# A change to a kernel

A Trainium2 kernel in raw Bass. Each change is traced through the code before it is run; then its result is given, and at the end why.

## The inputs

The reference program's inputs, by name, type and shape:

~~~text
x: float32 [6250, 64]
src: int32 [206250]
dst: int32 [206250]
edge_type_8: int32 [206250]
edge_weight: float32 [206250]
L0_gnn_conv_W: float32 [4, 64, 64]
L0_gnn_conv_b: float32 [4, 64]
L0_gnn_att_W: float32 [4, 1, 128]
L0_gnn_conv_nw: float32 [4, 64]
L0_gnn_conv_nb: float32 [4, 64]
L0_gnn_hid_W: float32 [4, 64, 64]
L0_gnn_hid_b: float32 [4, 64]
L0_gnn_hid_nw: float32 [4, 64]
L0_gnn_hid_nb: float32 [4, 64]
L1_gnn_head_w: float32 [64]
L1_gnn_head_b: float32 [1]
L1_gnn_tail_w: float32 [64]
L1_gnn_tail_b: float32 [1]
L1_gnn_rel_w: float32 [8]
L2_gnn_W1_root: float32 [64, 64]
L2_gnn_W1_rel: float32 [64, 64]
L2_gnn_b1: float32 [64]
L2_gnn_W2_root: float32 [64, 64]
L2_gnn_W2_rel: float32 [64, 64]
L2_gnn_b2: float32 [64]
~~~

## The kernel

This version passes the check below. Parts that the changes do not touch are left out, as marked.

~~~python
from contextlib import ExitStack
import concourse.bass as bass
from concourse import mybir
F32 = mybir.dt.float32
BF16 = mybir.dt.bfloat16
U8 = mybir.dt.uint8
FP8 = mybir.dt.float8e4
I32 = mybir.dt.int32
U16 = mybir.dt.uint16
ALU = mybir.AluOpType
ACT = mybir.ActivationFunctionType
AX = mybir.AxisListType.X
P = 128
N = 6250
F = 64
E = 206250
NB = -(-N // P)
NP = NB * P
LAST = N - (NB - 1) * P
TT = -(-E // P)
TF = 1620
EP = P * TF
LAYERS = 4
# ... lines 24 to 28 left out
NBK = CH // PB
TC = 108
LO = 112
H1 = 7
H2 = 8
HI = H1 * H2
BELOW = -2.0 ** 126
MID = 40
WIN = P
KC = 64
NCHUNK = TT * P // KC
NREC = EP // KC
KCOL = -(-NREC // P)
NRB = 74
NDB = NRB // 2
UC = 8
GU = KC // UC
HC = 2 * UC
HS = P // HC
PART = 4
EVERY = PART // 4
MIXED = (NB - 1) // PART * EVERY + 1
NWT = -(-NDB // 4)
NOROW = 100.0
# ... lines 53 to 58 left out
CAP = 1.0e38
SATURATED = 6.0e37
LEAST = 1.0e-37
# ... lines 62 to 65 left out
PARTS = [(0, 14), (14, 28), (28, 40), (40, NB)]
# ... lines 67 to 71 left out
def gnn(nc, x_in, src, dst, etype, eweight, conv_W, conv_b, att_W, conv_nw, conv_nb, hid_W, hid_b, hid_nw, hid_nb,
        head_w, head_b, tail_w, tail_b, rel_w, W1_root, W1_rel, b1, W2_root, W2_rel, b2, out):
    with ExitStack() as ctx:
        def sb(name, shape, dt=F32):
            return ctx.enter_context(nc.sbuf_tensor(name, shape, dt))
        def sem(name):
            return ctx.enter_context(nc.semaphore(name))
        def dram(name, shape, dt=F32):
            return nc.dram_tensor(name, shape, dt, kind="Internal").ap()
        src_pad = dram("src_pad", (EP,), I32)
        dst_pad = dram("dst_pad", (EP,), I32)
        ety_pad = dram("ety_pad", (EP,), I32)
        ew_pad = dram("ew_pad", (EP,))
        digit_rows = dram("digit_rows", (3, TF, P), U8)
# ... lines 86 to 91 stand in the diff
        lo_d = dram("lo_d", (EP,), U8)
        hi_d = dram("hi_d", (EP,), U8)
        d16_d = dram("d16_d", (EP,), U16)
        rec_d = dram("rec_d", (NREC, 4 * KC), U8)
        adj_d = dram("adj_d", (NRB, P, NB * P), U8)
        cw_d = dram("cw_d", (2, NDB, P, 5 * P), BF16)
        pads = [(src_pad, src), (dst_pad, dst), (ety_pad, etype), (ew_pad, eweight)]
        space = sb("space", [P, 41276])
        X = sb("X", [P, NB, F])
        V = sb("V", [P, NB, F])
        arena = space[:, 0:19360]
        flats = space[:, 19360:22600].rearrange("p (a t) -> p a t", a=2)
        cont = space[:, 22600:24220]
        reset = space[:, 24220:25840]
        U = space[:, 25840:34988]
        xT = space[:, 34988:41276]
        ident = sb("ident", [P, P])
# ... lines 109 to 113 left out
        ends = sb("ends", [P, NB], I32)
# ... lines 115 to 122 left out
        gath = sb("gath", [P, NB])
        small = sb("small", [P, 6, NB])
        lastc = sb("lastc", [P, 1])
        row_a = sb("row_a", [1, P])
        row_b = sb("row_b", [1, P + 1])
        rowc = sb("rowc", [1, 4, P])
# ... lines 129 to 150 left out
        half_rec = sb("half_rec", [P, NRB], I32)
# ... lines 152 to 156 left out
        VF = V[:, :, :].rearrange("p j f -> p (j f)")
        SQ = flats[:, :, :].rearrange("p a t -> p (a t)")[:, 0:NB * F].rearrange("p (j f) -> p j f", f=F)
        peF, zF = flats[:, 0, :], flats[:, 1, :]
        junk = VF[:, 1400:1400 + TF]
        relF = reset[:, :]
        def view(at, n, dt=F32):
            v = arena[:, at:at + n]
            return v if dt == F32 else v.bitcast(dt)
        at = 0
# ... lines 166 to 168 left out
        at = 4 * TF
# ... lines 170 to 179 left out
        assert at + TT + OR * CH * P // 4 <= 19360 and at + 3 * (TF // TC) * P <= 19360
        recs = view(3456, NRB * KC)
        lo_row = view(8192, NRB * KC // 2, BF16)
# ... lines 183 to 189 stand in the diff
        ohlo = space[:, at:at + HC * P].bitcast(BF16).rearrange("p (r s a e) -> p r s a e", r=2, a=P, e=2); at += HC * P
        ohhi = space[:, at:at + HC * NB].bitcast(BF16).rearrange("p (r s a e) -> p r s a e", r=2, a=NB, e=2); at += HC * NB
# ... lines 192 to 205 stand in the diff
        adj8 = view(at, 2 * NB * P // 4, U8).rearrange("p (h x) -> p h x", h=2); at += 2 * NB * P // 4
        adjb = view(at, 2 * NB * P // 2, BF16).rearrange("p (h x) -> p h x", h=2); at += 2 * NB * P // 2
# ... lines 208 to 215 left out
        def share(at, n, dt=F32):
            v = U[:, at:at + n]
            return v if dt == F32 else v.bitcast(dt)
# ... lines 219 to 225 left out
        d16 = share(6780 + TF // 2, TF // 2, U16)
        keylo = share(6780, KCOL * P // 2, BF16).rearrange("p (k a) -> p k a", a=P)
        keyhi = share(1920, KCOL * NRB // 2, BF16).rearrange("p (k a) -> p k a", a=NRB)
        at = 1920 + KCOL * NRB // 2
# ... lines 230 to 235 stand in the diff
        onesc = share(at, NRB); at += NRB
        run = share(at, 4 * NRB).rearrange("p (s b) -> p s b", s=4); at += 4 * NRB
        assert at <= 3840
        rec8 = recs.bitcast(U8).rearrange("p (b e) -> p b e", e=4 * KC)
        rec_lo, rec_hi = rec8[:, :, 0:KC], rec8[:, :, KC:2 * KC]
        rec_dst = recs.bitcast(U16).rearrange("p (b e) -> p b e", e=2 * KC)[:, :, KC:2 * KC]
        psum = ctx.enter_context(nc.psum_tensor("psum", [P, 8, 512], F32))
        pb = [psum[:, i, :] for i in range(8)]
# ... lines 244 to 264 left out
        last_ready = sem("last_ready"); row_psum = sem("row_psum"); crow_ready = sem("crow_ready")
        col_psum = sem("col_psum")
        logit_ready = sem("logit_ready"); exp_ready = sem("exp_ready")
        scan_ready = sem("scan_ready"); scan_stored = sem("scan_stored"); ends_gathered = [sem(f"ends_gathered{g}") for g in range(len(PARTS))]
# ... lines 269 to 274 left out
        at_psum = sem("at_psum"); at_read = sem("at_read")
        enc_ready = sem("enc_ready"); enc_stored = sem("enc_stored"); rec_stored = sem("rec_stored")
        keyz = sem("keyz"); key_loaded = sem("key_loaded"); key_onehot = sem("key_onehot"); key_psum = sem("key_psum")
        key_present = sem("key_present"); run_psum = sem("run_psum"); slot_ready = sem("slot_ready"); slot_psum = sem("slot_psum")
# ... lines 279 to 286 stand in the diff
        spot_ready = sem("spot_ready"); spotted = sem("spotted"); summed = sem("summed"); half_summed = sem("half_summed")
        adj_stored = [sem("adj_stored0"), sem("adj_stored1")]
# ... lines 289 to 300 left out
        def _(sp):
            sp.wait_ge(padz, 2)
            for k, (pad, full) in enumerate(pads):
# ... lines 304 to 308 left out
                elif k == 3:
                    sp.dma_start(pad[E:EP].rearrange("(a b) -> a b", a=10), fill.bitcast(F32)).then_inc(padded, 16)
                else:
                    sp.dma_start(pad[E:EP].rearrange("(a b) -> a b", a=10), fill).then_inc(padded, 16)
# ... lines 313 to 396 left out
            def scan_out(n, tile):
                sp.wait_ge(scan_ready, n + 1)
                sp.dma_start(scans_d.rearrange("(p t) a -> p (t a)", t=TF), tile).then_inc(scan_stored, 16)
            for k in range(LAYERS):
# ... lines 401 to 405 left out
                if k == 0:
                    sp.wait_ge(slot_ready, 1)
                    with nc.allow_non_contiguous_dma(reason="columns of halves of blocks"):
                        for table, halves in ((slot_rec, half_rec), (slot_dst, half_dst)):
                            for b in range(2):
                                for w in range(2):
                                    sp.dma_start(halves[KC * b:KC * b + KC, w:NRB:2], table[KC * w:KC * w + KC, b:NRB:2]).then_inc(half_moved, 16)
                if k == 1:
                    sp.wait_ge(code_read, CODES)
                    for n in range(2):
                        for which, tile in ((0, loT), (1, hiT)):
                            sp.dma_start(cw_d[n, :, :, which * P:(which + 1) * P].rearrange("d p x -> p d x"),
                                         tile.rearrange("p (d x) -> p d x", x=P)).then_inc(codes_stored, 16)
                if k == 2:
                    sp.wait_ge(w_kept, 1)
                    sp.dma_start(cw_d[1, :, :, 2 * P:5 * P].rearrange("d p x -> p d x"),
                                 w_keep.rearrange("p (d t) k c -> p d (t k c)", d=NDB)).then_inc(w_stored, 16)
                    sp.wait_ge(w_stored, 16)
                    sp.dma_start(etyI, ety_pad.rearrange("(p t) -> p t", t=TF)).then_inc(ety_loaded, 16)
# ... lines 425 to 430 left out
            sp.dma_start(xin[0:LAST, NB - 1, :], tail).then_inc(x_back, 16)
            sp.wait_ge(x_ready, 2 * LAYERS + 2)
# ... lines 433 to 457 stand in the diff
                        sp.wait_ge(adj_made, i * (4 * GU) + (2 * h + b + 1) * GU)
                        sp.sem_inc(sp_ok, 1)
                        at = slice(4 * i + 2 * h + b, 4 * i + 2 * h + b + 1) if isinstance(i, int) else bass.ds(i * 4 + (2 * h + b), 1)
                        sp.dma_start(adj_d[at].rearrange("b p x -> (b p) x"), adj[:, b, :, :].rearrange("p a s -> p (a s)")).then_inc(adj_stored[b], 16)
                if more:
# ... lines 463 to 469 stand in the diff
                        pair(n, i, h)
                pair(n, NDB // 2 - 1, 0)
# ... lines 472 to 478 stand in the diff
                    if n == 0:
# ... lines 480 to 485 left out
                with sp.Fori(1, NRB // 2) as i:
                    for h in range(2):
# ... lines 488 to 490 left out
                        sp.dma_start(adj8[:, h, :], adj_d[bass.ds(i * 2 + h, 1)].rearrange("b p x -> (b p) x")).then_inc(adj_loaded[h], 16)
# ... lines 492 to 497 left out
            sp.dma_start(V[:, :, :], x_d.rearrange("(j p) f -> p j f", p=P)).then_inc(x_back, 16)
# ... lines 499 to 506 left out
        def _(pool):
# ... lines 508 to 527 left out
            def scatter_heads(n):
# ... lines 529 to 531 left out
                for j in range(HI):
                    nc.gpsimd.indirect_dma_start(out=heads_d, out_offset=bass.IndirectOffsetOnAxis(ap=heads_at[0:LO, j:j + 1], axis=0),
                                                 in_=spread[0:LO, j:j + 1], in_offset=None).then_inc(heads_done, 16)
            def gather_ends(n, stored):
                pool.wait_ge(scan_stored, 16 * stored)
                for g, (lo, hi) in enumerate(PARTS):
                    for j in range(lo, hi):
                        nc.gpsimd.indirect_dma_start(out=gath[:, j:j + 1], out_offset=None, in_=scans_d,
                                                     in_offset=bass.IndirectOffsetOnAxis(ap=ends[:, j:j + 1], axis=0)).then_inc(ends_gathered[g], 16)
            def gather_chunks(out, table, each, lo=0, hi=NRB):
                for b in range(lo, hi):
                    nc.gpsimd.indirect_dma_start(out=out[:, b * each:(b + 1) * each], out_offset=None, in_=table,
                                                 in_offset=bass.IndirectOffsetOnAxis(ap=half_rec[:, b:b + 1], axis=0)).then_inc(
                                                     rec_rows if table is rec_d else weight_rows[b // 8], 16)
# ... lines 546 to 549 left out
            for k in range(LAYERS):
# ... lines 551 to 559 left out
                    records(0, NRB // 2)
# ... lines 561 to 569 stand in the diff
            nc.gpsimd.memset(xT[F:F + 1, :], 1.0).then_inc(ones_back, 1)
        @block.scalar
        def _(act):
            act.wait_ge(memz, 3)
            for c in range(TF // TC):
                act.wait_ge(low_psum, c + 1)
                nc.scalar.copy(srcR[:, c * P:(c + 1) * P], tb[c % 2][0:TC, 0:P]).then_inc(low_copied, 1)
            for g in range(4):
                act.wait_ge(bb_psum, g + 1)
                nc.scalar.copy(base_bc[:, g * (TT // 4):(g + 1) * (TT // 4)], pb[g][:, 0:TT // 4]).then_inc(bb_copied, 1)
            turned = [0]
            def copy_xt(lo, hi):
                for j in range(lo, hi, 4):
# ... lines 583 to 585 left out
                    nc.scalar.copy(xT[0:F, j * P:j * P + n], tb[(turned[0] - 1) % 2][0:F, 0:n]).then_inc(xt_copied, 1)
# ... lines 587 to 589 left out
            for j in range(NB):
                if j >= 1:
                    act.wait_ge(counted, j)
                nc.scalar.activation(signs, base_bc, ACT.Sign, bias=gath[:, j:j + 1], scale=-1.0,
                                     accum_out=small[:, 0, j:j + 1]).then_inc(counted, 1)
            act.wait_ge(rp_copied, 1)
            nc.scalar.dma_start(rowptr_d[0:NP].rearrange("(j p) -> j p", p=P), rowbox[0:NB, 0, :]).then_inc(rp_stored, 16)
# ... lines 597 to 642 left out
            nc.scalar.activation(peF, peF, ACT.Exp).then_inc(exp_ready, 1)
            def pair(n, i, h, unit=True, mix=True, put=True):
                D = i * 2 + (n * NDB + h)
                fixed = isinstance(i, int)
                for k in range(2 * GU):
                    b, c = k // GU, (k % GU) * UC
                    if unit:
                        u = i * (4 * GU) + (n * NDB * 2 * GU + h * 2 * GU + k + 1)
                        if n == 0:
                            if k % GU == 0 and not (fixed and i == 0 and h == 0):
                                act.wait_ge(adj_stored[b], i * 32 + 16 * h)
                            act.wait_ge(adj_psum, u)
                            nc.scalar.copy(adj[:, b, :, :].rearrange("p a (w s) -> p w a s", w=2)[:, :, :, c:c + UC],
                                           psum[:, 0:2, 0:UC * NB].rearrange("p w (s a) -> p w a s", a=NB)).then_inc(adj_made, 1)
                        act.wait_ge(wgt_psum, u)
                        if k == 0 and (n or not fixed or 2 * i + h > 1):
                            act.wait_ge(mixed, D - 1)
                        nc.scalar.copy(A[:, h, :, b * P:(b + 1) * P].rearrange("p a (w s) -> p w a s", w=2)[:, :, :, c:c + UC],
# ... lines 661 to 669 stand in the diff
                            act.wait_ge(slot_rows, D - 1)
                        act.wait_ge(mixed, D)
                        nc.scalar.copy(rowT[:, 1 - h, :], pb[6][:, 0:2 * P]).then_inc(rowt_ready, 1)
            def weighted_sum(n):
                pair(n, 0, 0, mix=False, put=False)
                pair(n, 0, 1, put=False)
                with act.Fori(1, NDB // 2) as i:
                    for h in range(2):
                        pair(n, i, h)
# ... lines 679 to 687 stand in the diff
                if before >= 2 or n:
                    act.wait_ge(applied, q * 4 + (n * NRB + r - 1))
                if load:
                    act.wait_ge(adj_loaded[r % 2], q * 32 + 16 * (n * (NRB // 2) + r // 2 + 1))
                    nc.scalar.copy(adjb[:, r % 2, 0:HALF], adj8[:, r % 2, 0:HALF]).then_inc(cast_act, 1)
# ... lines 693 to 709 left out
        def _(pe):
            pe.wait_ge(identz, 2)
            pe.wait_ge(loaded, 16 * NLOAD)
            for l in range(LAYERS):
                mm = nc.tensor.matmul(pb[4][0:F + 1, 2 * l:2 * l + 2], convw[:, l, :], attw[:, l, :], start=True, stop=True)
            for l in range(LAYERS):
                mm = nc.tensor.transpose(pb[5][0:F + 1, l * F:(l + 1) * F], hidw[:, l, :], ident[0:F, 0:F])
            for l in range(2):
                mm = nc.tensor.transpose(pb[5][0:F + 1, (LAYERS + l) * F:(LAYERS + l + 1) * F], rootw[:, l, :], ident[0:F, 0:F])
# ... lines 719 to 847 left out
            def products(n, weights, more):
                for g in range(NMG):
                    if g >= 6:
                        pe.wait_ge(mm_read, n * NMG + g - 5)
                    for j in range(8 * g, min(8 * g + 8, NB)):
                        o = pb[g % 6][:, (j - 8 * g) * F:(j - 8 * g + 1) * F]
                        nc.tensor.matmul(o, xT[0:F + 1, j * P:(j + 1) * P], weights, start=True, stop=False)
                        mm = nc.tensor.matmul(o, acc[0:F, j * P:(j + 1) * P], more, start=False, stop=True)
                    mm.then_inc(mm_psum, 1)
            def slots():
                pe.wait_ge(key_onehot, 1)
                for k in range(KCOL):
                    mm = nc.tensor.matmul(pb[5][:, 0:NRB], keylo[:, k, :], keyhi[:, k, :], start=(k == 0), stop=(k == KCOL - 1))
                mm.then_inc(key_psum, 1)
# ... lines 862 to 866 left out
            def codes():
                pe.wait_ge(lo_rows, 1)
                pe.wait_ge(hi_rows, 1)
                for g in range(CODES):
                    if g >= 4:
                        pe.wait_ge(code_read, g - 3)
                    row = lo_row if g % 2 == 0 else hi_row
                    for q in range(8 * (g // 2), min(8 * (g // 2) + 8, NDB)):
# ... lines 875 to 892 stand in the diff
            scalars(0)
            for k in range(LAYERS):
# ... lines 895 to 902 left out
                    slots()
# ... lines 904 to 917 stand in the diff
                early = k if isinstance(i, int) and n + i + h == 0 else 2
                ring = (k // 2) % 2
                if n == 0:
# ... lines 921 to 924 left out
                    for c in range(UC):
                        col = (k % 2) * UC + c
                        for w in range(2):
                            lo, hi = KC * w, KC * w + KC
                            mm = nc.tensor.matmul(psum[:, w, c * NB:(c + 1) * NB], ohlo[lo:hi, ring, col // 2, :, col % 2],
                                                  ohhi[lo:hi, ring, col // 2, :, col % 2], start=True, stop=True)
                    mm.then_inc(adj_psum, 1)
# ... lines 932 to 935 left out
                for c in range(UC):
                    col = (k % 2) * UC + c
                    for r in range(3):
                        for w in range(2):
                            lo, hi = KC * w, KC * w + KC
                            mm = nc.tensor.matmul(psum[:, 2 + 2 * (k % 2) + w, c * NB:(c + 1) * NB], ohlo[lo:hi, ring, col // 2, :, col % 2],
                                                  ohw[lo:hi, ring, r, col // 2, :, col % 2], start=(r == 0), stop=(r == 2))
# ... lines 943 to 963 stand in the diff
                        done = (k + 1) // EVERY * PART
                        for a in range(done - PART, min(done, NB)) if (k + 1) % EVERY == 0 else range(done, NB) if k == MIXED - 1 else ():
                            half = F * (a % 2)
                            mm = nc.tensor.matmul(pb[6][half:half + F, 0:2 * P], X[:, a, :], A[:, 1 - h, a, :], start=(a < 2), stop=(a >= NB - 2))
                        if k == MIXED - 1:
                            mm.then_inc(mixed, 1)
                    if mix and k == MIXED + 1:
                        pe.wait_ge(rowt_ready, D)
                        if put:
                            pe.wait_ge(summed, D - 1)
# ... lines 974 to 980 stand in the diff
                    for h in range(2):
                        pair(n, i, h)
                pair(n, NDB // 2, 0)
                pair(n, NDB // 2, 1, unit=False)
                pair(n, NDB // 2 + 1, 0, unit=False, mix=False)
            def block_step(n, q, r, before, load=True):
                if load:
# ... lines 988 to 991 left out
                    for a in range(NB):
                        mm = nc.tensor.matmul(pb[r % 2][:, 0:3 * F].rearrange("p (k f) -> p k f", k=3), adjb[:, r % 2, a * P:(a + 1) * P],
                                              pieces[:, :, a * F:(a + 1) * F], start=(a == 0), stop=(a == NB - 1))
                    mm.then_inc(applied, 1)
# ... lines 996 to 1002 left out
            def blocks(n):
# ... lines 1004 to 1009 left out
                for r in range(3):
# ... lines 1011 to 1023 stand in the diff
            for n in range(2):
                transpose_x(2 * LAYERS + 1 + n)
                blocks(n)
# ... lines 1027 to 1034 left out
        def _(dve):
            count = [0]
            def link(ins):
                count[0] += 1
                ins.then_inc(link_done, 1)
                dve.wait_ge(link_done, count[0])
# ... lines 1041 to 1048 left out
            nc.vector.tensor_scalar(ident[:, :], iota_row[:, 0:P], iota_col[:, 0:1], None, ALU.is_equal).then_inc(identz, 2)
# ... lines 1050 to 1174 left out
            def bc(v, lo, hi):
                return v[:, lo:hi].unsqueeze(2).to_broadcast([P, hi - lo, F])
# ... lines 1177 to 1193 left out
            def rmsnorm(l, which, lo, hi):
# ... lines 1195 to 1200 left out
                ins = nc.vector.tensor_tensor(X[:, lo:hi, :], v, b, ALU.add)
                ins.then_inc(x_ready if hi == NB else part_ready, 1)
            def layernorm():
                link(nc.vector.tensor_reduce(small[:, 4, :], V[:, :, :], AX, ALU.add))
                link(nc.vector.tensor_scalar(small[:, 4, :], small[:, 4, :], 1.0 / F, None, ALU.mult))
                link(nc.vector.tensor_tensor(V[:, :, :], V[:, :, :], bc(small[:, 4, :], 0, NB), ALU.subtract))
                ask()
                scale_rows(0, NB)
# ... lines 1209 to 1217 stand in the diff
                link(nc.vector.memset(row_b[:, P:P + 1] if back else row_b[:, 0:1], first))
                nc.vector.tensor_tensor_scan(way(row_b[:, 1 - back:P + 1 - back], back), way(row, back), way(row_a[:, :], back), first, op0,
                                             op1).then_inc(crow_ready, 1)
            def scan_on(n, tile, data, factors, op0, op1, back=0):
# ... lines 1222 to 1229 stand in the diff
                table_of(k)
                base = k * NCH
# ... lines 1232 to 1244 left out
                    two_picks(i)
                dve.wait_ge(pick_read, base + NCH)
# ... lines 1247 to 1286 stand in the diff
            def slots():
                dve.wait_ge(key_loaded, 32)
# ... lines 1289 to 1329 left out
            for k in range(LAYERS):
# ... lines 1331 to 1337 left out
                nc.vector.tensor_scalar(peF, peF, TOP, None, ALU.min).then_inc(logit_ready, 1)
                dve.wait_ge(exp_ready, k + 1)
                link(nc.vector.scalar_tensor_tensor(peF, peF, TINY, peF, ALU.is_ge, ALU.mult))
                scan(2 * k + 1, zF, peF, reset[:, :], rowc[:, 1, :], ALU.min, ALU.add, 0.0).then_inc(scan_ready, 1)
                if k == 0:
                    slots()
                if k == 1:
                    dve.wait_ge(rec_rows, 16 * NRB)
                    dve.wait_ge(half_moved, 128)
                    hi3 = hi_row.rearrange("p (b e) -> p b e", e=KC)
# ... lines 1348 to 1354 stand in the diff
                def convolved(g):
                    lo, hi = PARTS[g]
# ... lines 1357 to 1366 left out
                def hidden(g):
# ... lines 1368 to 1371 left out
                    nc.vector.scalar_tensor_tensor(V[:, lo:hi, :], p, 0.0, X[:, lo:hi, :], ALU.max, ALU.add).then_inc(part_read, 1)
# ... lines 1373 to 1395 left out
            link(scan(2 * LAYERS + 2, reset[:, :], peF, reset[:, :], rowc[:, 3, :], ALU.add, ALU.max, -CAP, back=1))
            link(nc.vector.tensor_tensor(zF, zF, reset[:, :], ALU.max))
            link(nc.vector.tensor_tensor(peF, peF, zF, ALU.subtract))
# ... lines 1399 to 1405 stand in the diff
            def onehots_of_step(n, i, h, t):
                done = i * (2 * HS) + (n * NDB * HS + h * HS + t)
# ... lines 1408 to 1412 left out
                if t == 0:
                    dve.wait_ge(cw_loaded[h], i * 16 + 16 * (n * (NDB // 2 + 1 - h) + 1))
                if not (isinstance(i, int) and n + i + h == 0 and t < 2):
                    dve.wait_ge(wgt_psum, i * (4 * GU) + 2 * (n * NDB * HS + h * HS + t - 1))
# ... lines 1417 to 1436 stand in the diff
                            else:
                                ins.then_inc(summed, 1)
                    if mix and t == 5:
                        for b in range(2):
                            block = bass.ds(i * 4 + (2 * h - 2 + b), 1) if not isinstance(i, int) else slice(4 * i + 2 * h - 2 + b, 4 * i + 2 * h - 1 + b)
                            ins = nc.vector.tensor_scalar(spot[:, 1 - h, b, :], iota_row[:, :], slot_rel[:, block], None, ALU.is_equal)
                        ins.then_inc(spot_ready, 1)
            def bases_of(i, count=4):
                return nc.values_load_multi_w_load_instructions(slot_base[0:1, bass.ds(i * 4 - 4, count)], engines=[mybir.EngineType.DVE],
# ... lines 1446 to 1451 stand in the diff
                    bases = bases_of(i)
# ... lines 1453 to 1474 stand in the diff
                if scale:
                    link(nc.vector.tensor_tensor(V[:, :, :], V[:, :, :], X[:, :, :], ALU.add))
            from_acc(0, True)
            layernorm()
            def block_step(n, q, r, before, load=True, row=True):
# ... lines 1480 to 1484 left out
                if row and before >= 2:
                    if before >= 4:
                        dve.wait_ge(placed, q * 4 + (n * NRB + r - 3))
                    nc.vector.tensor_reduce(rowsum[:, r % 2, :], thirds[r % 2], AX, ALU.add).then_inc(row_ready, 1)
# ... lines 1489 to 1493 left out
                if before >= 3:
                    o = (r - 3) % 4
                    first = nc.vector.value_load(slot_base[0:1, bass.ds(q * 4 + (r - 3), 1)], min_val=0, max_val=N - 1)
                    dve.wait_ge(placed, q * 4 + (n * NRB + r - 2))
                    win = acc[0:F, bass.ds(first, WIN)]
                    nc.vector.tensor_tensor(win, pb[2 + o][0:F, 0:P], win, ALU.add).then_inc(merged, 1)
                    dve.wait_ge(merged, q * 4 + (n * NRB + r - 2))
            def blocks(n):
# ... lines 1502 to 1557 left out
~~~

## The check

Each version is built for the chip and then run in the instruction-level simulator with its race detector on. The run must end, and the outputs must be finite and agree with the reference within bounds. A version can fail by a data race, a semaphore race, a deadlock, NaN or inf, wrong values, a read of memory that it has not written, or a refusal by the build. The simulator fills memory that was never written with NaN and refuses most reads of bytes that still belong to an earlier tile.

## Change 1, to the kernel above

~~~diff
--- before.py
+++ after.py
@@ -86,6 +86,7 @@
         onehots = dram("onehots", (NCH, P, CH * P), U8)
         heads_d = dram("heads_d", (EP, 1))
         scans_d = dram("scans_d", (EP, 1))
+        sums_d = dram("sums_d", (EP, 1))
         rowptr_d = dram("rowptr_d", (LO * HI + 16,))
         x_d = dram("x_d", (NP, F))
         rel_d = dram("rel_d", (P, TF))
@@ -183,7 +184,7 @@
         hi_row = view(10560, NRB * KC // 2, BF16)
         wrow = view(12928, NRB * KC)
         w_keep = view(3456, 3 * NRB * KC // 2, BF16).rearrange("p (t k c) -> p t k c", k=3, c=HC)
-        acc = arena[0:F + 1, 0:NP + WIN]
+        acc = arena[0:F, 0:NP + WIN]
         at = NP + WIN
         A = space[:, at:at + 4 * NB * P].rearrange("p (h a s) -> p h a s", h=2, s=2 * P); at += 4 * NB * P
         cw = space[:, at:at + 5 * P].bitcast(BF16).rearrange("p (h x) -> p h x", h=2); at += 5 * P
@@ -192,14 +193,12 @@
         ohw = space[:, at:at + 3 * HC * NB].bitcast(BF16).rearrange("p (r k s a e) -> p r k s a e", r=2, k=3, a=NB, e=2); at += 3 * HC * NB
         adj = space[:, at:at + NP // 2].bitcast(U8).rearrange("p (h a s) -> p h a s", h=2, s=P); at += NP // 2
         assert at <= 41276
-        w_cols = space[:, 23148:30252].bitcast(BF16).rearrange("p (t k c) -> p t k c", k=3, c=HC)
         loT = space[:, 30252:32620].bitcast(BF16)
         hiT = space[:, 32620:34988].bitcast(BF16)
         rowT = VF[:, 0:4 * P].rearrange("p (h x) -> p h x", h=2)
-        slots2 = VF[:, 4 * P:4 * P + 4 * (F + 1)].rearrange("p (h b x) -> p h b x", h=2, b=2)
+        slots2 = VF[:, 4 * P:4 * P + 4 * F].rearrange("p (h b x) -> p h b x", h=2, b=2)
         spot = VF[:, 8 * P + 4:12 * P + 4].rearrange("p (h b x) -> p h b x", h=2, b=2)
-        denom_half = VF[:, 2800:2800 + NRB]
-        denom = VF[:, 2874:2874 + NRB]
+        w_pair = VF[:, 2800:2800 + 2 * P].rearrange("p (h x) -> p h x", h=2)
         digits = VF[:, 1540:1540 + P].bitcast(BF16).rearrange("p (a e) -> p a e", e=2)
         w_left = VF[:, 1700:1700 + 1024].rearrange("p (h x) -> p h x", h=2)
         at = NP + WIN
@@ -230,6 +229,7 @@
         keyf = share(at, KCOL); at += KCOL
         keyi = share(at, 2 * KCOL, I32).rearrange("p (s k) -> p s k", s=2); at += 2 * KCOL
         keyb = share(at, KCOL, BF16).rearrange("p (s k) -> p s k", s=2); at += KCOL
+        sum_scan = share(3840, TF)
         upto = share(at, P // 2, BF16); at += P // 2
         every = share(at, P // 2, BF16); at += P // 2
         present = share(at, NRB // 2, BF16); at += NRB // 2
@@ -279,8 +279,8 @@
         rec_rows = sem("rec_rows"); lo_rows = sem("lo_rows"); hi_rows = sem("hi_rows")
         code_psum = sem("code_psum"); code_read = sem("code_read")
         half_moved = sem("half_moved"); weight_rows = [sem(f"weight_rows{q}") for q in range(NWT)]; wt_psum = sem("wt_psum"); wt_split = sem("wt_split")
-        wt_masked = sem("wt_masked"); denom_ready = sem("denom_ready"); denom_moved = sem("denom_moved"); denom_put = sem("denom_put")
-        w_kept = sem("w_kept"); codes_stored = sem("codes_stored"); w_stored = sem("w_stored"); w_split = sem("w_split"); w_first = sem("w_first"); w_rest = sem("w_rest"); cw_loaded = [sem("cw_loaded0"), sem("cw_loaded1")]
+        pair_rows = [sem("pair_rows0"), sem("pair_rows1")]; pair_psum = sem("pair_psum"); pair_step = sem("pair_step"); sums_stored = sem("sums_stored"); sums_gathered = sem("sums_gathered")
+        w_kept = sem("w_kept"); codes_stored = sem("codes_stored"); w_stored = sem("w_stored"); cw_loaded = [sem("cw_loaded0"), sem("cw_loaded1")]
         hi_made = sem("hi_made"); codes_ready = sem("codes_ready"); hot_ready = sem("hot_ready")
         adj_psum = sem("adj_psum"); adj_made = sem("adj_made"); wgt_psum = sem("wgt_psum"); wgt_made = sem("wgt_made")
         mixed = sem("mixed"); rowt_ready = sem("rowt_ready"); slot_rows = sem("slot_rows"); slots_copied = sem("slots_copied")
@@ -433,25 +433,11 @@
             sp.wait_ge(tile_saved, 16)
             sp.dma_start(relF, rel_d).then_inc(x_back, 16)
             pick_loads(LAYERS)
-            scan_out(LAYERS, peF)
-            sp.wait_ge(denom_ready, 1)
-            with nc.allow_non_contiguous_dma(reason="columns of halves of blocks"):
-                for b in range(2):
-                    for w in range(2):
-                        sp.dma_start(denom[KC * w:KC * w + KC, b:NRB:2], denom_half[KC * b:KC * b + KC, w:NRB:2]).then_inc(denom_moved, 16)
-            for q in range(NWT):
-                sp.wait_ge(w_split, q + 1)
-                lo, hi = 4 * q, min(4 * q + 4, NDB)
-                sp.dma_start(cw_d[0, lo:hi, :, 2 * P:5 * P].rearrange("d p x -> p d x"),
-                             w_cols[:, lo * HS:hi * HS, :, :].rearrange("p (d t) k c -> p d (t k c)", t=HS)).then_inc(w_rest if q else w_first, 16)
+            codes_of = [2 * P, 5 * P]
             def codes_in(n):
-                if n == 0:
-                    sp.wait_ge(codes_stored, 64)
-                    sp.wait_ge(w_first, 16)
-                else:
-                    sp.wait_ge(w_stored, 16)
+                sp.wait_ge(w_stored if n else codes_stored, 16 if n else 64)
                 for h in range(2):
-                    sp.dma_start(cw[:, h, :], cw_d[n, h]).then_inc(cw_loaded[h], 16)
+                    sp.dma_start(cw[:, h, 0:codes_of[n]], cw_d[n, h, :, 0:codes_of[n]]).then_inc(cw_loaded[h], 16)
             def pair(n, i, h, more=True):
                 if n == 0:
                     for b in range(2):
@@ -463,7 +449,7 @@
                     sp.wait_ge(hot_ready, i * (2 * HS) + (n * NDB * HS + (h + 1) * HS))
                     sp.sem_inc(sp_ok, 1)
                     at = slice(2 * i + h + 2, 2 * i + h + 3) if isinstance(i, int) else bass.ds(i * 2 + (h + 2), 1)
-                    sp.dma_start(cw[:, h, :], cw_d[n, at].rearrange("d p x -> (d p) x")).then_inc(cw_loaded[h], 16)
+                    sp.dma_start(cw[:, h, 0:codes_of[n]], cw_d[n, at, :, 0:codes_of[n]].rearrange("d p x -> (d p) x")).then_inc(cw_loaded[h], 16)
             def pairs(n):
                 with sp.Fori(0, NDB // 2 - 1) as i:
                     for h in range(2):
@@ -472,7 +458,9 @@
                 pair(n, NDB // 2 - 1, 1, more=False)
                 pair(n, NDB // 2, 0, more=False)
             codes_in(0)
-            sp.wait_ge(w_rest, 16 * (NWT - 1))
+            scan_out(LAYERS, peF)
+            sp.wait_ge(scan_ready, LAYERS + 2)
+            sp.dma_start(sums_d.rearrange("(p t) a -> p (t a)", t=TF), zF).then_inc(sums_stored, 16)
             pairs(0)
             def apply_loads(n):
                 for h in range(2):
@@ -561,9 +549,19 @@
                 if k == 1:
                     weights_of_edges(0, NRB // 2)
             scatter_heads(LAYERS)
-            pool.wait_ge(wt_psum, NWT)
             pool.wait_ge(scan_stored, 16 * (LAYERS + 1))
-            gather_chunks(wrow, scans_d.rearrange("(c e) a -> c (e a)", e=KC), KC)
+            for d in range(NDB):
+                if d >= 2:
+                    pool.wait_ge(pair_psum, d - 1)
+                for b in range(2):
+                    nc.gpsimd.indirect_dma_start(out=w_pair[:, d % 2, b * KC:(b + 1) * KC], out_offset=None,
+                                                 in_=scans_d.rearrange("(c e) a -> c (e a)", e=KC),
+                                                 in_offset=bass.IndirectOffsetOnAxis(ap=half_rec[:, 2 * d + b:2 * d + b + 1], axis=0)).then_inc(pair_rows[d % 2], 16)
+                if d == 1:
+                    pool.wait_ge(sums_stored, 16)
+                for j in range(7 * (d - 1), 7 * d) if 1 <= d <= NB // 7 else ():
+                    nc.gpsimd.indirect_dma_start(out=gath[:, j:j + 1], out_offset=None, in_=sums_d,
+                                                 in_offset=bass.IndirectOffsetOnAxis(ap=ends[:, j:j + 1], axis=0)).then_inc(sums_gathered, 16)
             for h in range(2):
                 pool.wait_ge(adj_stored[h], 16 * NDB)
             pool.wait_ge(summed, NDB)
@@ -661,9 +659,6 @@
                                        psum[:, 2 + 2 * (k % 2):4 + 2 * (k % 2), 0:UC * NB].rearrange("p w (s a) -> p w a s", a=NB)).then_inc(wgt_made, 1)
                     if put and k == 0:
                         act.wait_ge(slot_rows, D - 1)
-                        if n == 0:
-                            two = slice(4 * i + 2 * h - 4, 4 * i + 2 * h - 2) if fixed else bass.ds(i * 4 + (2 * h - 4), 2)
-                            nc.scalar.copy(slots2[:, h, :, F], denom[:, two]).then_inc(denom_put, 1)
                         nc.scalar.copy(slots2[:, h, :, 0:F], pb[7][:, 0:P].rearrange("p (b x) -> p b x", b=2)).then_inc(slots_copied, 1)
                     if mix and k == MIXED:
                         if n or not fixed or 2 * i + h > 1:
@@ -679,9 +674,8 @@
                 pair(n, NDB // 2, 0)
                 pair(n, NDB // 2, 1, unit=False)
                 pair(n, NDB // 2 + 1, 0, unit=False, mix=False)
-            act.wait_ge(w_first, 16)
-            act.wait_ge(w_rest, 16 * (NWT - 1))
-            act.wait_ge(denom_moved, 64)
+            act.wait_ge(scan_stored, 16 * (LAYERS + 1))
+            act.wait_ge(sums_stored, 16)
             weighted_sum(0)
             root_all()
             def block_step(n, q, r, before, load=True):
@@ -875,18 +869,15 @@
                         mm = nc.tensor.transpose(pb[g % 4].bitcast(BF16)[:, (q % 8) * P:(q % 8 + 1) * P], row[:, q * P:(q + 1) * P], ident_bf[:, :])
                     mm.then_inc(code_psum, 1)
                 pe.wait_ge(code_read, CODES)
-            def weights(n):
+            def weights():
                 for q in range(NWT):
-                    if n:
-                        pe.wait_ge(wt_masked, q + 1)
-                    else:
-                        pe.wait_ge(weight_rows[q], 16 * (min(8 * q + 8, NRB) - 8 * q))
+                    pe.wait_ge(weight_rows[q], 16 * (min(8 * q + 8, NRB) - 8 * q))
                     if q >= 4:
-                        pe.wait_ge(wt_split, n * NWT + q - 3)
+                        pe.wait_ge(wt_split, q - 3)
                     for j in range(4 * q, min(4 * q + 4, NDB)):
                         mm = nc.tensor.transpose(pb[q % 4][:, (j - 4 * q) * P:(j - 4 * q + 1) * P], wrow[:, j * P:(j + 1) * P], ident[:, :])
                     mm.then_inc(wt_psum, 1)
-                pe.wait_ge(wt_split, (n + 1) * NWT)
+                pe.wait_ge(wt_split, NWT)
             pe.wait_ge(bb_copied, 4)
             transpose_x(0)
             pe.wait_ge(xt_init, 2)
@@ -904,14 +895,13 @@
                 if k == 1:
                     codes()
                 if k == 2:
-                    weights(0)
+                    weights()
                 tail_of_layer(k)
             transpose_x(2 * LAYERS)
             scalars(LAYERS)
             pick(LAYERS)
-            for n in range(1, 3):
+            for n in range(1, 4):
                 carries(2 * LAYERS + n, back=int(n == 2))
-            weights(1)
             def products_of_unit(n, i, h, k):
                 u = i * (4 * GU) + (n * NDB * 2 * GU + h * 2 * GU + k + 1)
                 hot = i * (2 * HS) + (n * NDB * HS + h * HS + k // 2 + 1)
@@ -943,21 +933,20 @@
                 mm.then_inc(wgt_psum, 1)
             def pair(n, i, h, unit=True, mix=True, put=True):
                 D = i * 2 + (n * NDB + h)
-                M = F + 1 if n == 0 else F
                 for k in range(2 * GU):
                     if unit:
                         products_of_unit(n, i, h, k)
                     if put and k == 2:
-                        if n == 0:
-                            pe.wait_ge(denom_put, D - 1)
                         pe.wait_ge(slots_copied, D - 1)
                         pe.wait_ge(spot_ready, D - 1)
                         for b in range(2):
                             there = pb[7][:, (2 + b) * P:(3 + b) * P]
-                            mm = nc.tensor.matmul(there[0:M, :], slots2[:, h, b, 0:M], spot[:, h, b, :], start=True, stop=True)
+                            mm = nc.tensor.matmul(there[0:F, :], slots2[:, h, b, :], spot[:, h, b, :], start=True, stop=True)
                         mm.then_inc(spotted, 1)
                     if mix and k < MIXED:
                         if k == 0:
+                            if n == 0 and 2 <= D + 1 < NDB:
+                                pe.wait_ge(pair_step, 5 * (D + 1) + 1)
                             pe.wait_ge(wgt_made, i * (4 * GU) + (n * NDB * 2 * GU + h * 2 * GU))
                             if n or not isinstance(i, int) or 2 * i + h > 1:
                                 pe.wait_ge(rowt_ready, D - 1)
@@ -974,7 +963,15 @@
                         for b in range(2):
                             mm = nc.tensor.matmul(pb[7][:, b * F:(b + 1) * F], rowT[:, 1 - h, b * P:(b + 1) * P], fold[:, :], start=True, stop=True)
                         mm.then_inc(slot_rows, 1)
+                    if n == 0 and k == MIXED + 1 and D + 2 < NDB:
+                        turn_weights(D + 2)
+            def turn_weights(d):
+                pe.wait_ge(pair_rows[d % 2], 32 * (d // 2 + 1))
+                nc.tensor.transpose(pb[6][:, (2 + d % 2) * P:(3 + d % 2) * P], w_pair[:, d % 2, :], ident[:, :]).then_inc(pair_psum, 1)
             def weighted_sum(n):
+                if n == 0:
+                    turn_weights(0)
+                    turn_weights(1)
                 pair(n, 0, 0, mix=False, put=False)
                 pair(n, 0, 1, put=False)
                 for i in range(1, NDB // 2):
@@ -1011,13 +1008,12 @@
                     block_step(n, NRB // 4, r, 5, load=r < 2)
             def acc_rows(n):
                 pe.wait_ge(summed, (n + 1) * NDB)
-                M = F + 1 if n == 0 else F
                 for g in range(NB // 7):
                     if g >= 6:
                         pe.wait_ge(at_read, n * (NB // 7) + g - 5)
                     for j in range(7):
-                        mm = nc.tensor.transpose(pb[g % 6][:, j * M:(j + 1) * M], acc[0:M, (7 * g + j) * P:(7 * g + j + 1) * P],
-                                                 ident[0:M, 0:M])
+                        mm = nc.tensor.transpose(pb[g % 6][:, j * F:(j + 1) * F], acc[0:F, (7 * g + j) * P:(7 * g + j + 1) * P],
+                                                 ident[0:F, 0:F])
                     mm.then_inc(at_psum, 1)
             weighted_sum(0)
             acc_rows(0)
@@ -1209,9 +1205,9 @@
                 nc.vector.tensor_tensor(X[:, :, :], V[:, :, :], bc(small[:, 3, :], 0, NB), ALU.mult).then_inc(x_ready, 1)
             def way(a, back):
                 return a[:, ::-1] if back else a
-            def scan_rows(data, factors, op0, op1, first, back=0):
-                link(nc.vector.tensor_tensor_scan(junk, way(factors, back), way(data, back), first, op0, op1))
-                nc.vector.tensor_copy(lastc[:, :], junk[:, TF - 1:TF]).then_inc(last_ready, 1)
+            def scan_rows(data, factors, op0, op1, first, back=0, local=junk):
+                link(nc.vector.tensor_tensor_scan(local, way(factors, back), way(data, back), first, op0, op1))
+                nc.vector.tensor_copy(lastc[:, :], local[:, TF - 1:TF]).then_inc(last_ready, 1)
             def scan_carries(n, row, op0, op1, first, back=0):
                 dve.wait_ge(row_psum, n + 3)
                 link(nc.vector.tensor_copy(row_a[:, :], tb[0][0:1, 0:P]))
@@ -1222,8 +1218,8 @@
                 dve.wait_ge(col_psum, n + 1)
                 link(nc.vector.tensor_copy(carry[:, :], tb[1][:, 0:1]))
                 return nc.vector.tensor_tensor_scan(way(tile, back), way(factors, back), way(data, back), carry[:, 0:1], op0, op1)
-            def scan(n, tile, data, factors, row, op0, op1, first, back=0):
-                scan_rows(data, factors, op0, op1, first, back)
+            def scan(n, tile, data, factors, row, op0, op1, first, back=0, local=junk):
+                scan_rows(data, factors, op0, op1, first, back, local)
                 scan_carries(n, row, op0, op1, first, back)
                 return scan_on(n, tile, data, factors, op0, op1, back)
             def pick(k):
@@ -1247,40 +1243,21 @@
             def spread_heads(n, event):
                 dve.wait_ge(heads_loaded, 16 * (event + 2))
                 link(scan(n, zF, zF, cont[:, :], rowc[:, 0, :], ALU.mult, ALU.add, 0.0))
-            def weights(n):
-                def columns_of(q):
-                    return slice(4 * q * P, min(4 * q + 4, NDB) * P)
-                def mask(q):
-                    cols = columns_of(q)
-                    dve.wait_ge(weight_rows[q], 32 * (min(8 * q + 8, NRB) - 8 * q))
-                    nc.vector.scalar_tensor_tensor(wrow[:, cols], hi_row[:, cols], NOROW / 2, wrow[:, cols], ALU.is_lt, ALU.mult).then_inc(wt_masked, 1)
-                    dve.wait_ge(wt_masked, q + 1)
-                    each = wrow[:, cols].rearrange("p (c e) -> p c e", e=KC)
-                    ins = nc.vector.tensor_reduce(denom_half[:, 8 * q:min(8 * q + 8, NRB)], each, AX, ALU.add)
-                    if q == NWT - 1:
-                        ins.then_inc(denom_ready, 1)
-                out = w_cols if n else w_keep
-                if n:
-                    mask(0)
+            def weights():
                 for q in range(NWT):
-                    cols = columns_of(q)
+                    cols = slice(4 * q * P, min(4 * q + 4, NDB) * P)
                     wide = cols.stop - cols.start
                     rest_of = w_left[:, q % 2, 0:wide]
-                    if n and q + 1 < NWT:
-                        mask(q + 1)
-                    dve.wait_ge(wt_psum, n * NWT + q + 1)
+                    dve.wait_ge(wt_psum, q + 1)
                     nc.vector.tensor_copy(rest_of, pb[q % 4][:, 0:wide]).then_inc(wt_split, 1)
-                    dve.wait_ge(wt_split, n * NWT + q + 1)
-                    parts = [out[:, cols.start // HC:cols.stop // HC, r, :] for r in range(3)]
+                    dve.wait_ge(wt_split, q + 1)
+                    parts = [w_keep[:, cols.start // HC:cols.stop // HC, r, :] for r in range(3)]
                     rest_of = rest_of.rearrange("p (t c) -> p t c", c=HC)
                     link(nc.vector.tensor_copy(parts[0], rest_of))
                     link(nc.vector.tensor_tensor(rest_of, rest_of, parts[0], ALU.subtract))
                     link(nc.vector.tensor_copy(parts[1], rest_of))
                     ins = nc.vector.tensor_tensor(parts[2], rest_of, parts[1], ALU.subtract)
-                    if n:
-                        ins.then_inc(w_split, 1)
-                        dve.wait_ge(w_split, q + 1)
-                    elif q == NWT - 1:
+                    if q == NWT - 1:
                         ins.then_inc(w_kept, 1)
                     else:
                         link(ins)
@@ -1348,7 +1325,7 @@
                     link(nc.vector.tensor_tensor(hi3, rec_dst, half_dst[:, :].unsqueeze(2).to_broadcast([P, NRB, KC]), ALU.not_equal))
                     nc.vector.scalar_tensor_tensor(hi3, hi3, NOROW, rec_hi, ALU.mult, ALU.add).then_inc(hi_rows, 1)
                 if k == 2:
-                    weights(0)
+                    weights()
                 if k == 3:
                     nc.vector.memset(xin[:, NB - 1, :], 0.0).then_inc(xin_zero, 1)
                     relations()
@@ -1399,7 +1376,9 @@
             nc.vector.tensor_scalar(peF, peF, 0.0, None, ALU.min).then_inc(logit_ready, 1)
             dve.wait_ge(exp_ready, LAYERS + 1)
             nc.vector.memset(row_a[:, :], 0.0).then_inc(scan_ready, 1)
-            weights(1)
+            dve.wait_ge(scan_ready, LAYERS + 1)
+            link(nc.vector.tensor_scalar(reset[:, :], cont[:, :], CAP, None, ALU.mult))
+            scan(2 * LAYERS + 3, zF, peF, reset[:, :], rowc[:, 1, :], ALU.min, ALU.add, 0.0, local=sum_scan).then_inc(scan_ready, 1)
             def twice(n):
                 link(nc.vector.tensor_copy(digits, iota_bf[:, :].unsqueeze(2).to_broadcast([P, P, 2])))
                 link(nc.vector.memset(acc, 0.0))
@@ -1417,20 +1396,38 @@
                 nc.vector.tensor_tensor(ohhi[:, ring, :, :, :], pairs_of(cw[:, h, P + t * HC:P + (t + 1) * HC], NB), table(NB), ALU.is_equal).then_inc(hi_made, 1)
                 nc.vector.tensor_tensor(ohlo[:, ring, :, :, :], pairs_of(cw[:, h, t * HC:(t + 1) * HC], P), table(P), ALU.is_equal).then_inc(codes_ready, 1)
                 dve.wait_ge(hi_made, done + 1)
+                if n == 0 and t == 0:
+                    dve.wait_ge(pair_step, i * 10 + 5 * (h + 1))
                 three = cw[:, h, 2 * P + t * 3 * HC:2 * P + (t + 1) * 3 * HC].rearrange("p (k s e) -> p k s e", k=3, e=2).unsqueeze(3).to_broadcast([P, 3, UC, NB, 2])
                 each = ohhi[:, ring, :, :, :].unsqueeze(1).to_broadcast([P, 3, UC, NB, 2])
                 nc.vector.tensor_tensor(ohw[:, ring, :, :, :, :], each, three, ALU.mult).then_inc(hot_ready, 1)
-            def pair(n, i, h, bases, unit=True, mix=True, put=True):
+            def weights_of_pair(i, h, at):
+                first = i * 10 + at
+                dve.wait_ge(pair_psum, max(2, i * 2 + (at // 5 + 1)) if isinstance(i, int) else i * 2 + (at // 5 + 1))
+                rest_of = w_left[:, h, 0:P]
+                nc.vector.tensor_copy(rest_of, pb[6][:, (2 + h) * P:(3 + h) * P]).then_inc(pair_step, 1)
+                dve.wait_ge(pair_step, first + 1)
+                rest_of = rest_of.rearrange("p (t c) -> p t c", c=HC)
+                parts = [cw[:, h, 2 * P:5 * P].rearrange("p (t k c) -> p t k c", k=3, c=HC)[:, :, r, :] for r in range(3)]
+                nc.vector.tensor_copy(parts[0], rest_of).then_inc(pair_step, 1)
+                dve.wait_ge(pair_step, first + 2)
+                nc.vector.tensor_tensor(rest_of, rest_of, parts[0], ALU.subtract).then_inc(pair_step, 1)
+                dve.wait_ge(pair_step, first + 3)
+                nc.vector.tensor_copy(parts[1], rest_of).then_inc(pair_step, 1)
+                dve.wait_ge(pair_step, first + 4)
+                nc.vector.tensor_tensor(parts[2], rest_of, parts[1], ALU.subtract).then_inc(pair_step, 1)
+            def pair(n, i, h, bases, unit=True, mix=True, put=True, more=True):
                 D = i * 2 + (n * NDB + h)
                 for t in range(HS):
                     if unit:
                         onehots_of_step(n, i, h, t)
+                    if n == 0 and more and t == 0 and mix:
+                        weights_of_pair(i, 1 - h, 5 * h + 5)
                     if put and t == 2:
                         dve.wait_ge(spotted, D - 1)
-                        M = F + 1 if n == 0 else F
                         for b in range(2):
-                            win = acc[0:M, bass.ds(bases[2 * h + b], P)]
-                            ins = nc.vector.tensor_tensor(win, pb[7][0:M, (2 + b) * P:(3 + b) * P], win, ALU.add)
+                            win = acc[0:F, bass.ds(bases[2 * h + b], P)]
+                            ins = nc.vector.tensor_tensor(win, pb[7][0:F, (2 + b) * P:(3 + b) * P], win, ALU.add)
                             if b == 0:
                                 ins.then_inc(half_summed, 1)
                                 dve.wait_ge(half_summed, D - 1)
@@ -1446,6 +1443,9 @@
                                                                 min_val=0, max_val=N - 1)[1]
             def weighted_sum(n):
                 twice(n)
+                if n == 0:
+                    for h in range(2):
+                        weights_of_pair(0, h, 5 * h)
                 pair(n, 0, 0, None, mix=False, put=False)
                 pair(n, 0, 1, None, put=False)
                 with dve.Fori(1, NDB // 2) as i:
@@ -1453,22 +1453,23 @@
                     for h in range(2):
                         pair(n, i, h, bases)
                 bases = bases_of(NDB // 2)
-                pair(n, NDB // 2, 0, bases)
-                pair(n, NDB // 2, 1, bases, unit=False)
+                pair(n, NDB // 2, 0, bases, more=False)
+                pair(n, NDB // 2, 1, bases, unit=False, more=False)
                 bases = bases_of(NDB // 2 + 1, 2)
                 pair(n, NDB // 2 + 1, 0, bases, unit=False, mix=False)
                 dve.wait_ge(summed, (n + 1) * NDB)
             weighted_sum(0)
             def from_acc(n, scale):
-                M = F + 1 if scale else F
+                if scale:
+                    dve.wait_ge(sums_gathered, 16 * NB)
+                    link(nc.vector.tensor_scalar(small[:, 5, :], gath[:, :], LEAST, None, ALU.max))
+                    link(nc.vector.reciprocal(small[:, 5, :], small[:, 5, :]))
                 for g in range(NB // 7):
                     lo, hi = 7 * g, 7 * g + 7
                     dve.wait_ge(at_psum, n * (NB // 7) + g + 1)
-                    p = pb[g % 6][:, 0:7 * M].rearrange("p (j f) -> p j f", f=M)
+                    p = pb[g % 6][:, 0:7 * F].rearrange("p (j f) -> p j f", f=F)
                     if scale:
-                        link(nc.vector.tensor_scalar(small[:, 5, lo:hi], p[:, :, F], LEAST, None, ALU.max))
-                        link(nc.vector.reciprocal(small[:, 5, lo:hi], small[:, 5, lo:hi]))
-                        nc.vector.tensor_tensor(V[:, lo:hi, :], p[:, :, 0:F], bc(small[:, 5, :], lo, hi), ALU.mult).then_inc(at_read, 1)
+                        nc.vector.tensor_tensor(V[:, lo:hi, :], p, bc(small[:, 5, :], lo, hi), ALU.mult).then_inc(at_read, 1)
                     else:
                         nc.vector.tensor_tensor(V[:, lo:hi, :], p, X[:, lo:hi, :], ALU.add).then_inc(at_read, 1)
                 dve.wait_ge(at_read, (n + 1) * (NB // 7))
~~~

### Trace

**Step 1. Inventory, in diff order.**
- `sums_d` is a new DRAM buffer. `acc` loses row F. `w_cols`, `denom` and `denom_half` go; `w_pair` (VF 2800:3056) and `sum_scan` (U 3840:5460) arrive. `slots2` shrinks.
- Semaphores: `pair_rows`, `pair_psum`, `pair_step`, `sums_stored` and `sums_gathered` replace seven.
- SP: `codes_in(0)` now precedes `scan_out(LAYERS)`; for n=0 only columns 0:2P of `cw` load; `zF` goes to `sums_d`.
- Pool: gathers per pair into `w_pair`, and sums into `gath`.
- ACT: the denominator copy goes; two waits replace three.
- PE: a third carry, `turn_weights` into pb[6] columns 256:512, M becomes F.
- DVE: `scan` gains `local`; one more scan (number 2*LAYERS+3); `weights_of_pair` writes `cw` columns 2P:5P; `from_acc` divides by `gath`.

**Step 2. Counts.** NB=49, EP=207360, NRB=74, NDB=37, HS=8, GU=8, MIXED=13, 16 units per pair. Pool gathers `gath` at d=1..7, seven columns each: 49, matching `16 * NB`. PE runs carries 9, 10 and 11; DVE scans 9, 10 and 11. `scan_ready` reaches LAYERS+1 at the `row_a` memset and LAYERS+2 at the `zF` scan, as SP expects.

**Step 3. w_pair ring.** Pair 2 goes to slot 0 after `pair_psum` 1, when transpose 0 is done. PE waits `32 * (d // 2 + 1)`: 32 for pairs 0 and 1, 64 for 2 and 3, 608 for 36. Two gathers of 16 per pair give exactly these, and a slot's next gather starts only after its transpose. Neither overwrite nor early wait is found.

**Step 4. pair_step.** DVE pair D converts d=D+1. D=1: `weights_of_pair(0, 0, 10)`, `pair_psum` 3, steps 11 to 15. i=5, h=0: `(5, 1, 5)`, d=11, `pair_psum` 12, first=55. The last conversion is D=35, d=36, first=180; D=36 has `more=False`. `onehots_of_step` waits `i*10+5*(h+1)`: 5, 10, 15, and 185 at D=36. PE waits 5(D+1)+1: 11 at D=1, 181 at D=35, skipped at D=36. The chain agrees.

**Step 5. Does this cycle?** PE turns D+2 at k=14 of pair D. Pool needs transpose D for that gather, long done. DVE in pair D needs transpose D+1, turned in pair D-1. PE's k=0 wait follows products that need no DVE work past `hot_ready` of step 0, which DVE issues before the conversion. Pool's `sums_stored` wait at d=1 depends on SP and the DVE scan, neither needing later pairs. No cycle.

**Step 6. Bank 6.** Could the DVE read meet PE or ACT there? Mixing in pair D waits for the DVE read of d=D+1. ACT's `rowT` copy follows `mixed`. The next transpose follows `pe.wait_ge(rowt_ready, D)`, and DVE's next read follows that transpose. At D=0 PE has waited `hot_ready`, issued after DVE waited steps 6 to 9, so both first reads are over. The transpose's clearing of written-bits falls between groups, k=12 and k=0.

**Step 7. tb against bank 6.** Which banks `tb` names is not printed. If tb[0] is pb[6], its read is linked before `crow_ready`; the other mapping is left out.

**Step 8. Masking removed.** Unmasked weights multiply `ohhi`. A foreign edge has NOROW added to its code, matching no row below 49, and exp(min(..,0)) is finite, so zero results. `reset` is rebuilt from `cont` before the sum scan; left-out lines could alter `cont`, and no printed one does.

**Step 9. Early cw writes.** at = 6400; A ends at 31488; `cw` is space 31488:32128, inside `loT` (30252:32620). SP waits `codes_stored` 64 before loading. DVE's writes to columns 2P:5P follow `pair_psum`, behind Pool's `scan_stored`, behind SP's `scan_out`, behind that same `codes_stored` wait. So the `cw` writes are ordered after the `loT` stores. Other uses of U there are partly left out.

**Step 10. sum_scan.** U starts at space 25840, so `share(3840, TF)` is space 29680:31300. It meets `cw` nowhere, and A writes wait `sums_stored`. But `loT` begins at 30252, so columns 30252:31300 are the first 1048 words of `loT`. Their readers are SP's k=1 stores, `tile.rearrange(...)` with `.then_inc(codes_stored, 16)`. Is the scan's write ordered after them?

DVE's path: `exp_ready` LAYERS+1, then its own `scan_ready`, then `scan(..., local=sum_scan)`, whose first instruction writes `sum_scan`. Behind `exp_ready` lies ACT's Exp, waiting on DVE's logits and earlier picks. The only printed wait on `codes_stored` is in `codes_in(0)` on SP, and what SP issues after it (`cw` loads, `scan_out`) gates Pool, ACT and DVE's later `onehots_of_step`, not this scan.

Does SP's k=2 `w_stored` wait help? It observes a later DMA of the same queue. The Trainium skill's DMA page says completion is not FIFO per issuing engine, and that only the full semaphore count shows a DMA has finished, so it proves nothing about the `loT` reads. The former `w_cols` ended at 30252 exactly, and `junk` lies in V, so neither touched `loT` unordered. A wait in the left-out layer lines could close this; no printed line does.

**Step 11. Remaining places.** `w_pair` overlaps `junk` (VF 1400:3020), but the last `junk` scan precedes `scan_ready` LAYERS+1, and the new scan uses `sum_scan`. The `cw_d` slice still merges d of size one with p. `slots2` ends at VF 768. `cw_loaded` counts are unchanged.

**Step 12. Weighing.** Protocol, counts and arithmetic hold where visible. The one open place is DVE writing `sum_scan` over `loT` with no printed order after the `codes_stored` DMAs. In time they lie two layers apart, so values would likely survive, but a happens-before detector should object. The forecast is a data race there, with real doubt from the omitted lines.

Verdict before the run: it fails with a data race (chance of passing: 45 in 100).

### Result

The version passed the check. It also gave the right result on a Trainium2 chip.

## Why change 1 passed

A near version failed with a data race:

~~~text
PsumBankConflict: PSUM bank conflict (core 0): DVE READ(psum) and the earlier PE WRITE(psum) both use PSUM bank 6, partitions 0-31, and nothing orders them: the earlier instruction is PE instruction #25419 and engine DVE is only synchronized with PE instructions through #25418.
Prior Instruction I-13050 :  PE Matmult wait:S[pair_rows1]>=32 out=[dt.float32@psum_set+3456:[[4096, 128], [1, 128]]] in=[dt.float32@ident_set:[[128, 128], [1, 128]], dt.float32@V_set+2928:[[3136, 128], [1, 128]]] start_tensor_calc=True stop_tensor_calc=True is_transpose=True tile_size=(128, 128) tile_position=(0, 0)  update:S[pair_psum]++1
[cut]
~~~

From that version to this one:

~~~diff
--- before.py
+++ after.py
@@ -1404,5 +1404,5 @@
             def weights_of_pair(i, h, at):
                 first = i * 10 + at
-                dve.wait_ge(pair_psum, i * 2 + (at // 5 + 1))
+                dve.wait_ge(pair_psum, max(2, i * 2 + (at // 5 + 1)) if isinstance(i, int) else i * 2 + (at // 5 + 1))
                 rest_of = w_left[:, h, 0:P]
                 nc.vector.tensor_copy(rest_of, pb[6][:, (2 + h) * P:(3 + h) * P]).then_inc(pair_step, 1)
~~~

The riskiest access is DVE's first read of `pb[6]`. PE issues `turn_weights(0)` and `turn_weights(1)` back to back, into columns 256:384 and 384:512 of one bank. DVE's first conversion, `weights_of_pair(0, 0, 0)`, reads columns 256:384.

In the near version its wait was 0 * 2 + (0 // 5 + 1) = 1, met by the first transpose alone. The message names the other one. It waits `S[pair_rows1]>=32`, reads `V_set+2928` (2800 + 128, slot 1 of `w_pair`) and writes `psum_set+3456`, which is 6 * 512 + 384. DVE was ordered only through #25418, likely the first transpose.

Disjoint columns do not help: the Trainium skill's PSUM page says two engines on one bank and quadrant collide whatever the columns, and that semaphores must guard by bank. `max(2, ...)` raises that one wait to 2, so both transposes are complete. Every other integer-`i` call already asked for 2 or 3.

Later transposes need no such floor. At k=0 of mixing pair D, PE waits `pair_step` 5(D+1)+1, the end of the read for d=D+1, before `turn_weights(D + 2)` at k=14. Pair 0 does not mix; there `hot_ready` stands behind both first reads.

The trace in hindsight. Step 10 went wrong. It set aside `sp.wait_ge(w_stored, 16)` because completion is "not FIFO per issuing engine". The DMA page's case is a later DMA on fewer engines. Both stores here have 128 partitions outermost, so by its rule k is 16 for each, on the same queue. The page adds that when a later descriptor completes, an earlier one in that queue has finished reading. A full `w_stored` therefore implies the `loT` reads are over. SP then loads `etyI` and later `relF` for the work ahead of the scan; the consumers' waits are not all printed, so that last link is likely. The run reported no race there.

Step 6 asked the right question of bank 6, but it checked the first two reads only against later writes. It never set the first read against `turn_weights(1)`, and step 4 worked `pair_psum` only for 3 and 12. Evaluating `max(2, ...)` at `at` = 0 would have shown the one value the floor changes.

To carry over. When two PE writes share a PSUM bank with another engine's reads, check each read's wait against every write to that bank that may still be in flight, not only the write of its own columns. Before calling an earlier DMA's reads unordered after a later DMA's full semaphore, compare their queues and engine counts.
